# A change to a kernel

A Trainium2 kernel in raw Bass. Each change is traced through the code before it is run; then its result is given, and at the end why.

## The inputs

From the reference program:

~~~python
kernel_name = 'mk_lm_tower_d2_tok_ids768_r4_8aaa90'
~~~

The reference program's inputs, by name, type and shape:

~~~text
x: int32 [8, 512]
L0_tok_wte: float32 [50257, 192]
L0_tok_W_proj: float32 [512, 192]
L0_tok_ln_w: float32 [192]
L0_tok_ln_b: float32 [192]
L0_tok_W_val: float32 [512, 192]
L0_tok_W_out: float32 [192, 512]
L0_tok_trace0: float32 [8, 64, 64]
L0_attn_W_qkv: float32 [192, 576]
L0_attn_W_proj: float32 [192, 192]
L0_attn_b_proj: float32 [192]
L0_attn_proj_mat: float32 [44, 16]
L0_ffn_phi: float32 [192, 64, 1]
L0_ffn_scale: float32 [1]
L0_ffn_w1: float32 [64, 192, 768]
L0_ffn_b1: float32 [64, 768]
L0_ffn_w2: float32 [64, 768, 192]
L0_ffn_b2: float32 [64, 192]
L1_attn_w_qkv: float32 [192, 576]
L1_attn_b_qkv: float32 [576]
L1_attn_w_proj: float32 [192, 192]
L1_attn_b_proj: float32 [192]
L1_ffn_ln1_g: float32 [192]
L1_ffn_ln1_b: float32 [192]
L1_ffn_qkv_w: float32 [192, 576]
L1_ffn_qkv_b: float32 [576]
L1_ffn_proj_w: float32 [192, 192]
L1_ffn_proj_b: float32 [192]
L1_ffn_ln2_g: float32 [192]
L1_ffn_ln2_b: float32 [192]
L1_ffn_gate_w: float32 [192, 8]
L1_ffn_w1: float32 [8, 192, 768]
L1_ffn_b1: float32 [8, 768]
L1_ffn_w2: float32 [8, 768, 192]
L1_ffn_b2: float32 [8, 192]
~~~

## The kernel

This version passes the check below. Parts that the changes do not touch are left out, as marked.

~~~python
import concourse.bass as bass
from concourse import mybir
F32 = mybir.dt.float32
BF16 = mybir.dt.bfloat16
I32 = mybir.dt.int32
U32 = mybir.dt.uint32
ALU = mybir.AluOpType
ACT = mybir.ActivationFunctionType
AX = mybir.AxisListType
RED = bass.bass_isa.ReduceOp
P = 128
B, S, D = 8, 512, 192
# ... lines 13 to 17 left out
NH, HD = 12, 16
# ... lines 19 to 44 left out
        self.arena, self.at, self.end = arena, at, end
# ... lines 46 to 128 left out
    m.one = c(P, [1])
# ... lines 130 to 367 left out
def linear_attention(nc, m, io):
# ... lines 369 to 375 left out
    KVA = g2(2 * NF, [B, 2, 6, 2, HD])
# ... lines 377 to 383 left out
    zrow, mask, little = g1(P, [2 * RW]), g1(2 * NF, [2, HD]), g1(P, [1])
# ... lines 385 to 392 left out
    with nc.Block(no_gpsimd_drain=True) as block:
        @block.sync
        def _(sp):
            sp.dma_start(WT, io.la_WT[0:2 * D, :].rearrange("(s p) n -> p s n", s=4)).then_inc(s_w, 16)
            sp.wait_ge(s_bd, 1)
            for h in range(6):
                sp.dma_start(BD[h * HD:(h + 1) * HD, h * NF:(h + 1) * NF], io.la_projT).then_inc(s_w, 16)
# ... lines 400 to 407 left out
        def _(pool):
# ... lines 409 to 416 left out
            pool.affine_select(out=mask, in_=mask, compare_op=ALU.is_ge, fill=0.0, base=0,
                               pattern=[[-NF, 2], [0, HD]], channel_multiplier=1).then_inc(s_mask, 1)
            pool.wait_ge(s_mask, 2)
            pool.affine_select(out=mask, in_=mask, compare_op=ALU.is_ge, fill=0.0, base=NF - 1,
                               pattern=[[NF, 2], [0, HD]], channel_multiplier=-1).then_inc(s_mask, 1)
# ... lines 422 to 446 left out
        for at, w, bank, to in ((0, D + FH, 0, 0), (D + FH, FH, 1, D)):
# ... lines 448 to 542 left out
    HW = HD + 1
# ... lines 544 to 549 left out
    with nc.Block(no_gpsimd_drain=True) as block:
# ... lines 551 to 577 left out
        def _(v):
            for s in (vc, k1, kvb):
                s.start(v)
            for j in range(2):
                v.memset(V17[j][:, :, :, HD:HW], 1.0)
            def blocks(b):
                kvt.wait(v, b, 1)
                for g in range(2):
                    pair = ps[0:2 * NF, 6 + g, 0:3 * 8 * HW].rearrange(
                        "p (q w) -> p q w", q=3)[:, :, 0:2 * HW].rearrange("p q (k x) -> p q k x", k=2)
                    bc = mask[:, None, :, :].to_broadcast([2 * NF, 3, 2, HD])
                    out = KVA[:, bass.ds(b, 1), :, 3 * g:3 * g + 3, :, :].rearrange("p o w a k d -> p (o w) a k d")
                    v.tensor_tensor(out[:, 0], pair[:, :, :, HD:HW].to_broadcast([2 * NF, 3, 2, HD]), bc, ALU.mult)
                    ins = v.tensor_tensor(out[:, 1], pair[:, :, :, 0:HD], bc, ALU.mult)
# ... lines 592 to 596 left out
            def batch(b, j, behind, ahead=True):
                vp.wait(v, b, 1)
                kv.wait(v, b, -1)
                v.tensor_copy(V17[j][:, :, :, 0:HD].rearrange("p (a t) h d -> p a (t h) d", a=2),
                              ps[:, 0:2, 0:2 * D].rearrange("p a (n d) -> p a n d", d=HD)).then_inc(vc.sem, 1)
# ... lines 602 to 652 left out
    KX = [g4(2 * NF, [2, 6, 2, HD]) for _ in range(2)]
# ... lines 654 to 807 left out
    two = lambda parts, shape: [g2(parts, shape) for _ in range(2)]
# ... lines 809 to 819 left out
    g2.at = shared
# ... lines 821 to 1133 left out
def quantised_attention(nc, m, io):
# ... lines 1135 to 1144 left out
    after = g2.at
# ... lines 1146 to 1157 left out
    s_w, s_z, s_ch, s_am, s_ar, s_mg, s_tw, s_x = (sem(f"qa_{n}") for n in (
# ... lines 1159 to 1163 left out
    with nc.Block(no_gpsimd_drain=True) as block:
        @block.sync
        def _(sp):
# ... lines 1167 to 1169 left out
            sp.wait_ge(s_z, 2)
            for j in range(HG):
                rows = slice(32 * j, 32 * j + HD)
# ... lines 1173 to 1178 left out
        def _(pool):
            pool.memset(WPf, 0.0).then_inc(s_z, 1)
            pool.memset(BQ, 0.0).then_inc(s_z, 1)
            pool.memset(magic, MAGIC)
            pool.memset(WQ, 0.0)
            pool.memset(am, 0.0).then_inc(s_z, 1)
# ... lines 1185 to 1187 left out
        def _(v):
# ... lines 1189 to 1198 left out
            v.wait_ge(s_z, 3)
# ... lines 1200 to 1208 left out
            v.tensor_scalar(WQ[:, :, :, 0:HD],
                            Wf[:, :, 0:2 * D].rearrange("p c (h d) -> p c h d", d=HD), MAGIC, None, ALU.subtract)
# ... lines 1211 to 1221 left out
    with nc.Block(no_gpsimd_drain=True) as block:
# ... lines 1223 to 1257 left out
        def _(v):
# ... lines 1259 to 1293 left out
            l(v.tensor_scalar(c_exp, c_exp, HD ** -0.5, None, ALU.mult))
# ... lines 1295 to 1346 left out
    with nc.Block(no_gpsimd_drain=True) as block:
# ... lines 1348 to 1359 left out
        def _(v):
            rq.start(v)
            v.memset(ones, 1.0).then_inc(s_on, 1)
            with v.Fori(0, B // 2) as i:
                for j in range(2):
# ... lines 1365 to 1371 left out
                    rounded = TM[j][:, 0:T * D].rearrange("p (h d) -> p h d", d=HD)
                    v.tensor_scalar(VIb[:, :, HD:2 * HD], rounded, 0.0, None, ALU.mult)
                    v.tensor_scalar(VIb[:, :, 0:HD], rounded, MAGIC, None, ALU.subtract).then_inc(rq.sem, 1)
# ... lines 1375 to 1379 left out
        def _(sp):
            sp.wait_ge(s_on, 1)
            rq.wait(sp, B - 1, 3)
            for j in range(HG):
                rows = slice(32 * j + HD, 32 * j + HD + 3)
# ... lines 1385 to 1468 left out
    with nc.Block(no_gpsimd_drain=True) as block:
# ... lines 1470 to 1512 left out
        def _(sp):
# ... lines 1514 to 1516 left out
            for q in range(HG):
                for g in range(NG):
                    row, at = 32 * q + HD, 3 * (q * NG + g)
# ... lines 1520 to 1627 left out
            def round_out(b, j):
                to.wait(v, b, 1)
                pr.wait(v, b, -1)
                v.tensor_scalar(OQs[j], TMP.rearrange("p (g s) -> p g s", g=NG), MAGIC, None,
                                ALU.subtract).then_inc(oq.sem, 1)
            def add(b, j):
                Hb = m.H[:, bass.ds(b, 1), :, :].rearrange("p o t d -> p (o t) d")
                pr.wait(v, b, 1)
                v.scalar_tensor_tensor(out=Hb, in0=ps[:, 4 * j:4 * j + T, 0:D], scalar=s_out, in1=Hb, op0=ALU.mult,
                                       op1=ALU.add).then_inc(hh.sem, 1)
                hh.wait(v, b, 1)
                v.tensor_tensor(Hb, Hb, bp[:, None, :].to_broadcast([P, T, D]), ALU.add).then_inc(s_e, 1)
                v.wait_ge(s_e, 3 + b + 1)
                for t in range(T):
                    v.bn_stats(m.ST[:, bass.ds(b, 1), t, :].rearrange("p o k -> p (o k)"), Hb[:, t, :])
            round_out(0, 0)
            with v.Fori(0, B // 2 - 1) as i:
                for j in range(2):
                    round_out(2 * i + (j + 1), 1 - j)
                    add(2 * i + j, j)
            round_out(B - 1, 1)
            add(B - 2, 0)
            add(B - 1, 1)
        @block.scalar
        def _(act):
            to.start(act)
            act.wait_ge(s_e, 3)
            with act.Fori(0, B) as b:
                oq.wait(act, b, 0)
                act.activation(TMP, OF[:, b, :, :].rearrange("p g s -> p (g s)"), ACT.Identity, bias=magic,
                               scale=inv3).then_inc(to.sem, 1)
        @block.tensor
        def _(pe):
            pr.start(pe)
            with pe.Fori(0, B // 2) as i:
                for j in range(2):
                    b = 2 * i + j
                    oq.wait(pe, b, 1)
                    hh.wait(pe, b, -1)
                    for t in range(T):
                        for g in range(NG):
                            ins = pe.matmul(ps[:, 4 * j + t, 0:D], OQs[j][:, g, t * P:(t + 1) * P], WPb[:, g, :],
                                            start=(g == 0), stop=(g == NG - 1))
                    ins.then_inc(pr.sem, 1)
def prev(eng, signal, i, j):
    n = signal.per
    eng.wait_ge(signal.sem, n * (2 * i + j) + (signal.credit - n))
PAIRS = ((0, 0), (0, 1), (0, 2), (1, 0), (1, 1), (2, 0))
KR = HD * len(PAIRS)
def routed_attention(nc, m, io):
    g2 = Cut(m.arena, R_AT, END)
    ST_ = [[g2(KR + 3, [NH, S], BF16) for _ in range(2)] for _ in range(2)]
    V = g2(P, [B, T * NH * 2 * HD])
    MX = g2(P, [B, T, NH])
    Wp, bp = g2(P, [NG, D]), g2(P, [D])
    spare = g2(P, [1])
    mark = g2.at
    XN, XT = g2(P, [T, D]), g2(DC + 1, [NC, S])
    QK = [g2(DC, [NC, S]) for _ in range(2)]
    PT = [[g2(DC, [NC, S], BF16) for _ in range(3)] for _ in range(2)]
    W, gb = g2(DC + 1, [NC, 3 * D]), g2(DC, [2, NC])
    ps, ra = m.ps, m.wk[1]
    parts, shifts = io.ra_parts, io.ra_shifts
    sem = lambda name: SEMS.new(nc, name)
    ln_v, ln_s = layer_norm_constants(nc, m, "ra_ln")
    s_w, s_z, s_ch, s_v4, s_s4 = (sem(f"ra_{n}") for n in (
        "weights_loaded", "padding_set", "prep_chain", "var_ready", "std_ready"))
    with nc.Block(no_gpsimd_drain=True) as block:
        @block.sync
        def _(sp):
            sp.dma_start(W[0:DC], io.ra_W.rearrange("(c p) n -> p c n", c=NC)).then_inc(s_w, 16)
            sp.dma_start(W[DC:DC + 1, 0, :], io.ra_b[None, :]).then_inc(s_w, 16)
            sp.dma_start(bp, io.ra_bproj.partition_broadcast(P)).then_inc(s_w, 16)
            with nc.allow_non_contiguous_dma(reason="a few hundred words"):
                sp.dma_start(gb[:, 0, :], io.ra_ln1_g.rearrange("(c p) -> p c", c=NC)).then_inc(s_w, 16)
                sp.dma_start(gb[:, 1, :], io.ra_ln1_b.rearrange("(c p) -> p c", c=NC)).then_inc(s_w, 16)
            sp.wait_ge(s_z, 1)
            for j in range(HG):
                sp.dma_start(Wp[32 * j:32 * j + HD], io.ra_Wproj.rearrange(
                    "(g j d) n -> j d g n", g=NG, j=HG)[j]).then_inc(s_w, 16)
# ... lines 1708 to 1717 stand in the diff
            l = Link(v, s_ch)
            l(v.scalar_tensor_tensor(out=m.wk[2], in0=m.var, scalar=1.0 / D, in1=m.rstd, op0=ALU.mult,
                                     op1=ALU.mult))
            l(v.tensor_tensor(m.wk[2], m.wk[2], m.rstd, ALU.mult))
            v.sem_inc(s_v4, 1)
# ... lines 1723 to 1729 stand in the diff
        def _(act):
            ln_s(act)
            act.wait_ge(s_v4, 1)
            act.activation(m.wk[2], m.wk[2], ACT.Sqrt, bias=m.eps).then_inc(s_s4, 1)
    S1 = lambda n, per=1, credit=1: Signal(nc, f"ra_{n}", per, credit)
    NU = 2 * NH
    xn, xt, xc, qp, qc, vd = S1("rows_normed"), S1("rows_turned"), S1("rows_turned_copied"), \
        S1("qkv_products", 5), S1("q_k_copied", 4), S1("v_stored")
    rest, p1, p2 = S1("part0_off", 2), S1("part1_rounded", 2), S1("part2_stored", 2)
    u1, mx = S1("scores", NU, NU + 1), S1("row_max", NU, 2)
    s_wr = [sem(f"ra_parts{k}_stored") for k in range(2)]
    ld = [sem(f"ra_stacks{j}_loaded") for j in range(2)]
    NLD = 2 * len(PAIRS)
    def load_stacks(eng, b, j, done, sides=(0, 1)):
        for k in sides:
            for n, pair in enumerate(PAIRS):
                src = parts[bass.ds(b, 1)].rearrange("o k n f (j d) s -> (o k) n d (f j) s", d=HD)[k, pair[k]]
                eng.dma_start(ST_[j][k][HD * n:HD * n + HD, :, :], src).then_inc(done, 16)
    with nc.Block(no_gpsimd_drain=True) as block:
        @block.vector
        def _(v):
            for s in (xn, mx):
                s.start(v)
            def norm(b):
                xt.wait(v, b, 0)
                for t in range(T):
                    ins = v.tensor_scalar(XN[:, t, :], m.H[:, bass.ds(b, 1), t, :].rearrange("p o d -> p (o d)"),
                                          m.mean[:, bass.ds(b, 1), t], ra[:, bass.ds(b, 1), t],
                                          ALU.subtract, ALU.mult)
                ins.then_inc(xn.sem, 1)
            def maxima(b, units):
                for n in units:
                    u1.wait(v, b, n + 1)
                    v.tensor_reduce(MX[:, bass.ds(b, 1), 2 * (n % 2):2 * (n % 2) + 2, n // 2].rearrange(
                        "p o t -> p (o t)"), ps[:, 2 * (n % 2):2 * (n % 2) + 2, :], AX.X, ALU.max).then_inc(mx.sem, 1)
            def batch(b, ahead):
                if ahead:
                    norm(b + 2)
                maxima(b, range(NU))
            norm(0)
            norm(1)
            with v.Fori(0, B - 2) as b:
                batch(b, True)
            batch(B - 2, False)
            batch(B - 1, False)
        @block.scalar
        def _(act):
            for s in (xc, qc, vd, p1):
                s.start(act)
            for k in range(2):
                act.sem_inc(s_wr[k], 1)
            with act.Fori(0, B) as b:
                xt.wait(act, b, 1)
                for c in range(NC):
                    ins = act.activation(XT[0:DC, c, :], ps[0:DC, 4 + c, :], ACT.Identity, bias=gb[:, 1, c:c + 1],
                                         scale=gb[:, 0, c:c + 1])
                ins.then_inc(xc.sem, 1)
                for k in range(2):
                    act.wait_ge(s_wr[k], 16 * 3 * b + 1)
                for s in range(2 * NC):
                    k, c = s // NC, s % NC
                    if c == 0:
                        p2.wait(act, b, k - 1)
                    qp.wait(act, b, s + 1)
                    bank = ps[0:DC, (6, 7, 4, 5)[s], :]
                    act.activation(QK[k][:, c, :], bank, ACT.Copy)
                    act.activation(PT[k][0][:, c, :], bank, ACT.Copy).then_inc(qc.sem, 1)
                for k in range(2):
                    rest.wait(act, b, k + 1)
                    act.activation(PT[k][1], QK[k], ACT.Copy).then_inc(p1.sem, 1)
                qp.wait(act, b, 5)
                Vb = V[:, bass.ds(b, 1), :].rearrange("p o (t h k d) -> p (o t) h k d", t=T, h=NH, k=2)
                for u in range(2):
                    ins = act.activation(Vb[:, 2 * u:2 * u + 2, :, 0, :],
                                         ps[:, 6 + u, 0:2 * D].rearrange("p (t h d) -> p t h d", t=2, h=NH), ACT.Copy)
                ins.then_inc(vd.sem, 1)
        @block.gpsimd
# ... lines 1807 to 1819 stand in the diff
                for j in range(2):
                    b = 2 * i + j
                    for k in range(2):
                        p2.wait(sp, b, k + 1)
                        for n in range(3):
                            dst = parts[bass.ds(b, 1)].rearrange("o k n f c s -> (o k) n c f s")[k, n]
                            sp.dma_start(dst, PT[k][n]).then_inc(s_wr[k], 16)
                    prev(sp, u1, i, j)
                    for k in range(2):
                        sp.wait_ge(s_wr[k], 16 * 3 * (b + 1) + 1)
                        load_stacks(sp, b, j, ld[j], (k,))
        @block.tensor
        def _(pe):
            for s in (xt, qp, u1):
                s.start(pe)
            def turn(b, c):
                if c == 0:
                    xn.wait(pe, b, 1)
                    qc.wait(pe, b, 0)
                for t in range(T):
                    ins = pe.transpose(ps[0:DC, 4 + c, t * P:(t + 1) * P], XN[:, t, c * DC:(c + 1) * DC], m.ident)
                if c == NC - 1:
                    ins.then_inc(xt.sem, 1)
            def product(b, s, c):
                if s == 0 and c == 0:
                    vd.wait(pe, b, 0)
                    xc.wait(pe, b, 1)
                rows = DC + 1 - c
                ins = pe.matmul(ps[0:DC, (6, 7, 4, 5)[s], :], W[0:rows, c, s * DC:(s + 1) * DC], XT[0:rows, c, :],
                                start=(c == 0), stop=(c == NC - 1))
                if c == NC - 1:
                    ins.then_inc(qp.sem, 1)
            def values(b, t):
                if t == 0:
                    qc.wait(pe, b, 2)
                for c in range(NC):
                    rows = DC + 1 - c
                    ins = pe.matmul(ps[:, 6 + t // 2, t % 2 * D:(t % 2 + 1) * D], XT[0:rows, c, t * P:(t + 1) * P],
                                    W[0:rows, c, 2 * D:3 * D], start=(c == 0), stop=(c == NC - 1))
                if t == T - 1:
                    ins.then_inc(qp.sem, 1)
            pieces = [(turn, c) for c in range(NC)] + [(product, s, c) for s in range(2 * NC) for c in range(NC)] + \
                [(values, t) for t in range(T)]
            def scores(b, j, n):
                h = n // 2
                mx.wait(pe, b, n - 1)
                for t in (2 * (n % 2), 2 * (n % 2) + 1):
                    ins = pe.matmul(ps[:, t, :], ST_[j][0][0:KR, h, t * P:(t + 1) * P],
                                    ST_[j][1][0:KR, h, :], start=True, stop=True)
                ins.then_inc(u1.sem, 1)
            def batch(b, i, j, ahead):
                pe.wait_ge(ld[j], 16 * NLD * (i + 1))
                for n in range(NU):
                    scores(b, j, n)
                    if ahead and 0 < n <= len(pieces):
                        piece, *which = pieces[n - 1]
                        piece(b + 2, *which)
            for b in range(2):
                for piece, *which in pieces:
                    piece(b, *which)
            with pe.Fori(0, B // 2 - 1) as i:
                for j in range(2):
                    batch(2 * i + j, i, j, True)
            batch(B - 2, B // 2 - 1, 0, False)
            batch(B - 1, B // 2 - 1, 1, False)
    g3 = Cut(m.arena, mark, END)
    BPP, BT = g3(P, [B * T, P], BF16), g3(3 * NH, [B, S], BF16)
    BP = BPP[:, :, 0:3 * NH].rearrange("p n (k h) -> p n k h", k=3)
    M = MX.rearrange("p b t h -> p (b t) h")
    s_c, s_bz, s_bt, s_bc, s_sh = (sem(f"ra_shift_{n}") for n in ("chain", "zeroed", "turned", "copied", "stored"))
    with nc.Block(no_gpsimd_drain=True) as block:
        @block.gpsimd
        def _(pool):
            pool.memset(BPP, 0.0).then_inc(s_bz, 1)
        @block.vector
        def _(v):
            l = Link(v, s_c)
            l(v.tensor_scalar(M, M, -1.0, None, ALU.mult))
            v.wait_ge(s_bz, 1)
            for k in range(3):
# ... lines 1900 to 1922 left out
    VS = [g4(P, [T, NH, 2, HD]) for _ in range(2)]
# ... lines 1924 to 1932 left out
    with nc.Block(no_gpsimd_drain=True) as block:
        @block.sync
        def _(sp):
            with sp.Fori(0, B // 2) as i:
                for j in range(2):
# ... lines 1938 to 1940 left out
                    sp.dma_start(ST_[j][0][KR:KR + 3, :, :], shifts[bass.ds(b, 1)].rearrange(
                        "o (k h) s -> (o k) h s", k=3)).then_inc(sl[j], 16)
                    prev(sp, av, i, j)
                    sp.dma_start(VS[j].rearrange("p t h k d -> p (t h k d)"),
                                 V[:, bass.ds(b, 1), :].rearrange("p o n -> p (o n)")).then_inc(sl[j], 16)
        @block.tensor
        def _(pe):
            for s in (st, av, pr):
                s.start(pe)
            def scores(b, j, e):
                g, c = e // 2 // T, e // 2 % T
                ex.wait(pe, b, e - 2)
                for q in range(2):
                    h = HG * g + 2 * (e % 2) + q
                    ins = pe.matmul(ps[:, 2 * (e % 3) + q, :], ST_[j][1][0:KR + 3, h, c * P:(c + 1) * P],
                                    ST_[j][0][0:KR + 3, h, :], start=True, stop=True)
# ... lines 1957 to 2005 left out
        def _(act):
            ex.start(act)
            with act.Fori(0, B) as b:
                for e in range(2 * NS):
                    st.wait(act, b, e + 1)
                    av.wait(act, b, e // 2 - 1)
                    act.activation(PF[e // 2 % 2][:, 2 * (e % 2):2 * (e % 2) + 2, :],
                                   ps[:, 2 * (e % 3):2 * (e % 3) + 2, :], ACT.Exp, scale=HD ** -0.5
                                   ).then_inc(ex.sem, 1)
        @block.vector
        def _(v):
# ... lines 2017 to 2029 left out
            def batch(b, j, behind):
# ... lines 2031 to 2039 left out
                for g in range(NG):
# ... lines 2041 to 2044 left out
                    link(v.stream_shuffle(OT[:, g, :], OS[:, g, :], mask=[HD + n % HD for n in range(32)]))
# ... lines 2046 to 2164 left out
    MB, before, allb = r(P, [NR, NX], BF16), r(P, [P], BF16), r(P, [P], BF16)
# ... lines 2166 to 2270 left out
    two = lambda shape: [w(P, shape) for _ in range(2)]
# ... lines 2272 to 2476 left out
~~~

## The check

Each version is built for the chip and then run in the instruction-level simulator with its race detector on. The run must end, and the outputs must be finite and agree with the reference within bounds. A version can fail by a data race, a semaphore race, a deadlock, NaN or inf, wrong values, a read of memory that it has not written, or a refusal by the build. The simulator fills memory that was never written with NaN and refuses most reads of bytes that still belong to an earlier tile.

## Change 1, to the kernel above

~~~diff
--- before.py
+++ after.py
@@ -1708,10 +1708,6 @@
         @block.gpsimd
         def _(pool):
             pool.memset(Wp, 0.0).then_inc(s_z, 1)
-            pool.memset(V.rearrange("p b (n k d) -> p (b n) k d", k=2, d=HD)[:, :, 1, :], 1.0).then_inc(s_z, 1)
-            pool.wait_ge(s_z, 2)
-            for j in range(2):
-                pool.memset(ST_[j][1][KR:KR + 3, :, :], 1.0).then_inc(s_z, 1)
         @block.vector
         def _(v):
             ln_v(v)
@@ -1723,7 +1719,6 @@
             v.wait_ge(s_s4, 1)
             l(v.reciprocal(ra, m.wk[2]))
             l(v.tensor_tensor(ra, ra, m.rstd, ALU.mult))
-            v.wait_ge(s_z, 4)
             v.wait_ge(s_w, 16 * (5 + HG))
             v.memset(XT[DC:DC + 1, 0, :], 1.0)
         @block.scalar
@@ -1807,13 +1802,22 @@
         def _(pool):
             rest.start(pool)
             p2.start(pool)
-            with pool.Fori(0, B) as b:
+            def split(b):
                 for k in range(2):
                     qc.wait(pool, b, 2 * k + 2)
                     pool.tensor_tensor(QK[k], QK[k], PT[k][0], ALU.subtract).then_inc(rest.sem, 1)
                 for k in range(2):
                     p1.wait(pool, b, k + 1)
                     pool.tensor_tensor(PT[k][2], QK[k], PT[k][1], ALU.subtract).then_inc(p2.sem, 1)
+            with pool.Fori(0, 2) as b:
+                split(b)
+            pool.memset(V.rearrange("p b (n k d) -> p (b n) k d", k=2, d=HD)[:, :, 1, :], 1.0).then_inc(s_z, 1)
+            for j in range(2):
+                pool.wait_ge(s_z, 2 + j)
+                pool.memset(ST_[j][1][KR:KR + 3, :, :], 1.0).then_inc(s_z, 1)
+            with pool.Fori(2, B) as b:
+                split(b)
+            pool.wait_ge(s_z, 4)
         @block.sync
         def _(sp):
             with sp.Fori(0, B // 2) as i:
~~~

### Trace

1. Hunks in order.
 - Prep block, pool: the memset of V's k=1 half, `pool.wait_ge(s_z, 2)` and the two memsets of `ST_[j][1][KR:KR + 3]` leave. `pool.memset(Wp, 0.0)` stays (s_z to 1).
 - Prep block, vector: `v.wait_ge(s_z, 4)` leaves.
 - Main block, pool: the loop body becomes `split(b)`, run by `Fori(0, 2)` and `Fori(2, B)`. Between them stand the V memset and the two ST_ memsets, with s_z waits of 2 and 3. `pool.wait_ge(s_z, 4)` ends the stream.

2. What did the removed vector wait protect? It covered completion of all four pool memsets before the prep block ended, which matters under `no_gpsimd_drain=True`. Only Wp is still set there. SP does `sp.wait_ge(s_z, 1)` before the HG DMAs into Wp, and vector keeps `v.wait_ge(s_w, 16 * (5 + HG))`, which counts those DMAs. The remaining memset is therefore complete before vector leaves the block.

3. s_z by hand.
 - Wp memset: 1, in the prep block.
 - V memset: 2. Wait 2 passes, ST_[0][1] memset: 3. Wait 3 passes, ST_[1][1] memset: 4. The last wait is 4.
 - Each value has one producer, and the pool waits for each before issuing the next increment. The old reader of 1 (SP) ran a block earlier. No wait has two candidate increments, and none depends on another engine in this block.

4. Does splitting the loop disturb rest and p2? B = 8. Trips 0 and 1, then 2 through 7, give eight calls with the same b values as before. Each adds 2 to rest and 2 to p2, per=2 as declared. `start` remains ahead of both loops and runs once. Signal's body is left out, but its waits take b as an argument, and vector already mixes loop trips with the constants `B - 2` and `B - 1`. At b=2 the pool waits for `qc.wait(pool, 2, 2)`, as before, only later.

5. Can the late memsets close a cycle? After split(1), ScalarE may wait on rest for b=2, SP on p2 for b=2, and TensorE on qc. ScalarE and SP wait for the pool, while the pool waits only on its own s_z increments. The memsets finish unaided and split(2) follows. This costs delay only.

6. Does the V memset overlap ScalarE's writes? For b=0, 1 or later ScalarE may write at the same time:
 - ScalarE: `Vb[:, 2 * u:2 * u + 2, :, 0, :]`, layout (t h k d), k=0.
 - Pool: `"p b (n k d) -> p (b n) k d"`, index k=1, n = T*NH = 48.
 Each 32-element group is 16 words of k=0 then 16 words of k=1. ScalarE touches words 0 to 15, pool 16 to 31, with 64-byte runs meeting but sharing no byte. The row is 8*48*32 = 12288 words, and the memset covers 6144 of them. A detector that compared enclosing ranges would object; these sets are disjoint.

7. Do the ST_ memsets meet the stack loads? PAIRS has six entries, so KR = 96 and the memset covers partitions 96 to 98. `load_stacks` writes `HD * n:HD * n + HD`, n up to 5, ending at partition 95. TensorE reads `ST_[j][1][0:KR, ...]`, again ending at 95. Even with loads for b=0 and b=1 in flight, partitions differ. Start 96 is a quadrant boundary, and the operands are the same SBUF memsets as before, on GpSimd.

8. Are adjacent pool instructions safe? The Trainium skill's GPSIMD page warns that consecutive Pool instructions are no barrier between its cores. The memsets read nothing; split touches QK and PT, distinct Cut allocations from V and ST_. The final subtraction of split(1) may still be running without harm. split(2) likewise never reads V or ST_.

9. Who needs the ones first? The scores here stop at row KR. Full `KR + 3` rows are read by the later block's `ST_[j][1][0:KR + 3, ...]`, and V is loaded into VS there. Both stand after the end of this block, where the pool first executes `pool.wait_ge(s_z, 4)`. With values serial, 4 implies all three memsets landed, so skipping the drain does not expose them. Nothing printed overwrites them: ScalarE writes only k=0, DMA only rows below 96, and g3 starts at `mark`, beyond V and ST_.

10. Every suspicion closes. No buffer grows, no new operand form appears. The riskiest new access is the V memset beside ScalarE's live stores, closed by index k=1 against k=0; the cross-block readers are closed by `pool.wait_ge(s_z, 4)`. The residual doubt is Signal and Fori's unseen bodies and the granularity of race detection. The forecast is that the version passes.

Verdict before the run: it passes the check (chance of passing: 86 in 100).

### Result

The version passed the check. It also gave the right result on a Trainium2 chip.

## Why change 1 passed

A near version failed with a data race:

~~~text
RaceCondition: Serialization hazard (Pool instruction with Q7 core 6 writing SBUF partitions 96-111 then Pool instruction with Q7 core 0 writing SBUF partitions 96-111): the earlier instruction is Pool instruction #339 and engine Pool is only synchronized with Pool instructions through #336 when the current instruction issues; two Q7 cores both reading, or both writing, the same 16 SBUF partitions at the same time can corrupt data and hang the Pool engine (seen on trn2 hardware). Make the Pool engine wait for the earlier instruction's completion before it issues the current one.
Earlier instruction:
[cut]
~~~

From that version to this one:

~~~diff
--- before.py
+++ after.py
@@ -1814,4 +1814,5 @@
             pool.memset(V.rearrange("p b (n k d) -> p (b n) k d", k=2, d=HD)[:, :, 1, :], 1.0).then_inc(s_z, 1)
             for j in range(2):
+                pool.wait_ge(s_z, 2 + j)
                 pool.memset(ST_[j][1][KR:KR + 3, :, :], 1.0).then_inc(s_z, 1)
             with pool.Fori(2, B) as b:
~~~

The place most easily broken is the pair of neighbouring GpSimd writes, the V memset and then `pool.memset(ST_[j][1][KR:KR + 3, :, :], 1.0)`. V starts at partition 0, so Q7 core 6 writes 96-111. The ST_ operand starts at KR = 96, and cores are counted from the operand's start, so core 0 writes 96-98. These are different tensors, but two cores on the same 16 partitions. The rule comes from the message: two cores both writing the same 16 partitions at once can corrupt data and hang the engine.

`pool.wait_ge(s_z, 2 + j)` keeps it right: at j=0 the value 2 exists only once the V memset has completed. The near version lacks just that line, and its message names core 6, then core 0, on 96-111. Instruction #339 is likely the V memset. At j=1 both writes start at 96, so the same core serves them; that wait is not what this message shows to be needed.

In the earlier kernel the removed `pool.wait_ge(s_z, 2)` did this work. After the loop, `pool.wait_ge(s_z, 4)` also puts the ST_ writes before the later `pool.memset(BPP, 0.0)`, which starts at 0. The chip run reported a right result.

The trace in hindsight. The forecast was right, but the core-on-core write hazard was never tested. Step 3 came nearest, noting that the pool waits for each memset; it used this for semaphore counts only. Its "the pool waits for each" is false for Wp: the pool has no s_z wait between the Wp memset and the V memset, and only SP waits for the value 1. Step 8 asked about neighbouring Pool instructions and closed on "The memsets read nothing", which is true but leaves out two cores writing the same partitions.

Step 6 is false in "For b=0, 1 or later": ScalarE stores V for b=2 only after `rest.wait(act, b, k + 1)`, met by split(2), which issues after the V memset completed. The store for b=0 is over as well: `product` for b=1 first does `vd.wait(pe, b, 0)`, and split(1), which stands ahead of the memset, waits for the copies made from those products. Only b=1 can overlap. Step 10 is false in "The riskiest new access is the V memset beside ScalarE's live stores": the near version failed on the Pool pair.

The pass settles the doubts about race granularity and the unseen Signal and Fori bodies for this build.

To carry over. When GpSimd instructions are moved next to each other, work out from each operand's start partition which Q7 core serves each 16 partitions, and require a completion wait where two different cores write the same ones, even in different tensors.
